# A change to a kernel

A Trainium2 kernel in raw Bass. Each change is traced through the code before it is run; then its result is given, and at the end why.

## The inputs

From the reference program:

~~~python
kernel_name = 'mk_xattn_ffn_d1_seqx_r4_b8bc81'
~~~

The reference program's inputs, by name, type and shape:

~~~text
x: float32 [8, 112, 1024]
ctx_4096: float32 [8, 375, 1024]
L0_xattn_Wq: float32 [1024, 4096]
L0_xattn_Wk: float32 [1024, 512]
L0_xattn_Wv: float32 [1024, 512]
L0_xattn_Wo: float32 [4096, 1024]
L0_ffn_gate_w: float32 [1024, 8]
L0_ffn_up_w: float32 [1024, 2048]
L0_ffn_down_w: float32 [2048, 1024]
L0_ffn_fc1_w: float32 [1024, 512]
L0_ffn_fc2_w: float32 [512, 1024]
L0_ffn_expert_w: float32 [512, 512]
L0_ffn_ln_gamma: float32 [1024]
L0_ffn_ln_beta: float32 [1024]
~~~

## The kernel

This version passes the check below. Parts that the changes do not touch are left out, as marked.

~~~python
from contextlib import ExitStack
import concourse.bass as bass
from concourse import mybir
F32 = mybir.dt.float32
F32R = mybir.dt.float32r
ALU = mybir.AluOpType
ACT = mybir.ActivationFunctionType
AX = mybir.AxisListType
P = 128
B, SQ, HID = 8, 112, 1024
SC = 375
NH, NKV, D = 32, 4, 128
G = NH // NKV
INT, LAT, NE = 2048, 512, 8
KEYS = SC + SQ
KP = 488
KT = KP // 4
ROWS = B * SQ
RT = ROWS // P
PARTS = ((0, 4 * P), (4 * P, ROWS))
NK = HID // P
QC = G * SQ
QT = QC // P
QH = QC // 2
SLAB = NK * P
SCALE = float(D) ** -0.5
XT_STORED = 16 * NK * 4
FREE = 16
EPS = 1e-5
T_Q = 0
T_WO = T_Q + NH
T_FC1 = T_WO + NKV * NK
T_EXP = T_FC1 + LAT // P
T_FC2 = T_EXP + LAT // P // 2
T_FFN = T_FC2 + HID // P // 2
N_SLABS = T_FFN + 4 * NK
EDGE = 4
SLAB_AT = (2 * list(range(EDGE)) + list(range(EDGE, NH - EDGE)) + 2 * list(range(NH - EDGE, NH))
# ... lines 39 to 42 left out
P_WO = P_Q3 + 2 * EDGE
P_SEG2 = P_WO + (NKV - 1) * NK
P_FC1 = P_SEG2 + 2 * NK
P_EXP = P_FC1 + 2 * (LAT // P)
P_FC2 = P_EXP + LAT // P // 2
P_FFN = P_FC2 + HID // P // 2
P_SEG3 = P_FFN + 3 * NK
N_POS = P_SEG3 + 2 * NK
assert N_POS == len(SLAB_AT)
def both(what, r):
    return [(what, r, 0), (what, r, 1)]
def weave(products, between):
    return [g for j, p in enumerate(products) for g in [p] + between.get(j, [])]
# ... lines 56 to 76 left out
C_KV = C_Q3 + len(SEG_Q3)
C_WO = C_KV + 8 * B
C_SEG2 = C_WO + (NKV - 1) * 2 * NK
C_FFN = C_SEG2 + len(SEG2)
C_SEG3 = C_FFN + 3 * 2 * NK
WITH_HI = ("ln", "q", "n", "fc1", "exp")
def hi_before(segment, start):
    out = [start]
    for g in segment:
        out.append(out[-1] + (g[0] in WITH_HI))
    return out
# ... lines 88 to 90 left out
H_KV = H_Q3[-1]
H_SEG2 = hi_before(SEG2, H_KV + 8 * B)
H_FFN = H_SEG2[-1]
L_FFN = 2 * (LAT // P)
def xattn_ffn(nc, x, ctxT, slabs, wkv, gate, gamma, beta, out):
    with ExitStack() as top:
        def sb(name, cols, dt=F32):
            return top.enter_context(nc.sbuf_tensor(name, [P, cols], dt))
        def sem(name):
            return top.enter_context(nc.semaphore(name))
        def sems(name, n):
            return [sem(f"{name}{j}") for j in range(n)]
        def dram(name, shape):
            return nc.dram_tensor(name, shape, F32).ap()
# ... lines 105 to 111 left out
        RA = sb("act_region", 2 * 2 * NK * KP, F32R)
        RB = sb("mid_region", 16384, F32R)
        RC = sb("slab_split", 4 * SLAB, F32R)
        RD = sb("small_region", 2048, F32R)
        RAW = sb("slab_raw", 2 * SLAB)
        FB = sb("tile_region", 4096)
        YR = sb("y_region", NK * ROWS)
# ... lines 119 to 122 left out
        def part(t, at, n):
            return t[:, at:at + n]
        def rows_hl(region, tiles):
            views, at_ = [], 0
            for first, end in PARTS:
                n = tiles * (end - first)
                views.append([part(region, at_ + l * n, n).rearrange("p (k n) -> p k n", k=tiles) for l in range(2)])
                at_ += 2 * n
            return views
        XT = rows_hl(RA, NK)
        AT = [part(RA, l * NK * ROWS, NK * ROWS).rearrange("p (g n) -> p g n", g=G) for l in range(2)]
        HT = [[part(RA, (2 * j + l) * NK * KP, NK * KP).rearrange("p (k n) -> p k n", k=NK)
               for l in range(2)] for j in range(2)]
        IN = rows_hl(RA, NK)
        PIECE = 2 * 512
        WKV = [[part(RB, (2 * j + l) * PIECE, PIECE) for l in range(2)] for j in range(8)]
        at = 0
        QB = [part(RB, at + s * 2 * QC, 2 * QC) for s in range(2)]
        at += 4 * QC
        KB = [part(RB, at + s * 2 * KP, 2 * KP) for s in range(2)]
        at += 4 * KP
        VB = [part(RB, at + s * 8 * D, 8 * D) for s in range(2)]
        assert at + 16 * D <= 8 * PIECE
        PT = [part(RB, 8 * PIECE + l * 4 * QC, 4 * QC).rearrange("p (t n) -> p t n", t=4) for l in range(2)]
        X2 = rows_hl(RB, NK)
        WS = [[part(RC, (2 * s + l) * SLAB, SLAB) for l in range(2)] for s in range(2)]
        KVST = [[part(RD, (2 * s + l) * 512, 512) for l in range(2)] for s in range(2)]
        QSTV = [part(RD, s * 1024, 1024).rearrange("p (l n) -> p l n", l=2) for s in range(2)]
        KVSTV = QSTV
        GT = [part(RD, l * NK * P, NK * P).rearrange("p (k n) -> p k n", k=NK) for l in range(2)]
        RAWS = [part(RAW, s * SLAB, SLAB) for s in range(2)]
        PRAW = [part(FB, j * PIECE, PIECE) for j in range(2)]
        CRAW = part(FB, 0, NK * SC).rearrange("p (k n) -> p k n", k=NK)
        PR = [part(FB, i * KP, KP) for i in range(QT)]
        XIN = [part(FB, s * HID, HID) for s in range(2)]
        XN = part(FB, 2 * HID, HID)
        BETA = part(FB, 3 * HID, HID)
        RWREP = part(FB, 0, ROWS).rearrange("p (r n) -> p r n", r=RT)
        RWB = part(FB, HID, ROWS)
        LGT = part(FB, 2 * HID, ROWS)
        RELU = part(FB, 3 * HID, 512)
        SQT = part(FB, 3 * HID + 512, 512)
        GAMMA = part(FB, 0, HID)
        XB = [part(FB, (1 + s) * HID, HID) for s in range(2)]
        CEN = part(FB, 3 * HID, HID)
        X7 = YR[:, :].rearrange("p (r n) -> p r n", r=RT)
        Y = YR[:, :].rearrange("p (k n) -> p k n", k=NK)
# ... lines 170 to 172 left out
        rs = small[:, 40:40 + RT]
        negmax = small[:, 48:48 + QT]
        rowsum = small[:, 56:56 + QT]
        rrow = small[:, 64:64 + QT]
        rw = small[:, 72:72 + RT]
        lg = small[:, 80:80 + RT * NE]
        top8 = small[:, 144:144 + RT * NE]
        bank = [top.enter_context(nc.psum_tensor(f"bank{j}", [P, 512], F32)) for j in range(8)]
        GB = [bank[7], bank[3], bank[4], bank[5]]
        SB, AV = bank[0:3], bank[5:7]
        order = [GB[(C_WO + j) % 4] for j in range(4)]
        LAST_USE = [j for j in range(4) if order[j] is not bank[5]]
        TB = [order[j] for j in LAST_USE]
        LAST_USE.append([j for j in range(4) if order[j] is bank[5]][0])
        RING = [0, 1, 2, 0, 1, 2, 1]
        FREED_BY = [4 - QT, 0, 0, 1, 2, 3, 5]
        def gb(c):
            return GB[c % 4]
# ... lines 191 to 230 left out
        s_av = sem("av_done")
        s_avh = sem("av_hi")
        s_avl = sem("av_lo")
        s_zero = sem("y_zeroed")
        s_gz = sem("gate_zeroed")
# ... lines 236 to 242 left out
        def f32(ap):
            return ap.bitcast(F32)
        def piece(j, l):
            return RB[:, bass.ds((2 * j + l) * PIECE, PIECE)]
        def row_tile(xt, l, r, h):
            return xt[r // 4][l][:, 4 * h:4 * h + 4, (r % 4) * P:(r % 4 + 1) * P]
        @block.sync
        def _(sp):
            def load_slab(p, s, slab):
                sp.wait_ge(s_wlo, p - 1)
                sp.dma_start(RAWS[s], slabs[slab]).then_inc(s_raw[s], 16)
            def next_slab(p):
                if p + 2 < N_POS:
                    load_slab(p + 2, p % 2, SLAB_AT[p + 2])
            def next_slabs(p0, n):
                assert SLAB_AT[p0 + 2:p0 + n + 2] == list(range(SLAB_AT[p0 + 2], SLAB_AT[p0 + 2] + n))
                with sp.Fori(0, n // 2) as i:
                    for s in range(2):
                        load_slab(p0 + 2 + 2 * i + s, s, SLAB_AT[p0 + 2] + 2 * i + s)
# ... lines 262 to 268 left out
            def store_q(kv, g, h, c, slot):
                sp.wait_ge(s_ev, c + 1)
                first, end = PARTS[h]
                sp.dma_start(q_d[kv, :, :, g, first:end],
                             f32(QSTV[slot][:, :, 0:end - first])).then_inc(s_qst[slot], 16)
            def store_q_of(segment, c0, p):
                for j, g in enumerate(segment):
                    if g[0] == "q" and g[1] == p:
                        store_q(g[2] // G, g[2] % G, g[3], c0 + j, g[1] % 2)
            next_slab(0)
# ... lines 279 to 282 left out
            def q_position(p, s, m_hi, m_lo, c):
                load_slab(p + 2, s, p + 2 - EDGE)
                for h in range(2):
                    store_q(m_hi, m_lo, h, c + h, h)
            def q_heads(kv, first, n):
                for g in range(first, first + n):
                    m = kv * G + g
                    q_position(m + EDGE, g % 2, kv, g, C_Q2 + 2 * (m - EDGE))
# ... lines 291 to 299 left out
            def latents(b, j):
                for l in range(2):
                    sp.dma_start(f32(HT[j][l][:, :, SC:KEYS]), xt_d[:, l, :, bass.ds(b * SQ, SQ)]).then_inc(s_lat[j], 16)
# ... lines 303 to 330 left out
            def load_qk(kv, b, n, s):
                for l in range(2):
                    sp.dma_start(f32(QB[s])[:, l * QC:(l + 1) * QC].rearrange("p (g c) -> p g c", g=G),
                                 q_d[kv, :, l, :, bass.ds(b * SQ, SQ)]).then_inc(s_qk[s], 16)
                sp.dma_start(f32(KB[s]), k_f[n]).then_inc(s_qk[s], 16)
            def load_v(n, s):
                sp.dma_start(f32(VB[s])[0:KT, :], v_f[n]).then_inc(s_v[s], 16)
# ... lines 338 to 351 left out
            def next_qk(kv, b, n, s):
                sp.wait_ge(s_s, QT * n)
                load_qk(kv, b, n + 1, s)
            def this_v(n, s):
                sp.wait_ge(s_av, 2 * (n - 1))
                load_v(n, s)
            def first_steps(kv):
                with sp.Fori(0, 2) as i:
                    for j in range(2):
                        n = kv * B + 2 + 2 * i + j
                        next_qk(kv, 3 + 2 * i + j, n, 1 - j)
                        this_v(n, j)
# ... lines 364 to 377 left out
            for n in range(NKV * B - 2, NKV * B):
                if n + 1 < NKV * B:
                    next_qk(NKV - 1, B - 1, n, (n + 1) % 2)
                this_v(n, n % 2)
            sp.wait_ge(s_t, QT * NKV * B)
            sp.dma_start(BETA, beta.partition_broadcast(P)).then_inc(s_misc, 16)
            sp.dma_start(gate_raw[:, :], gate).then_inc(s_misc, 16)
# ... lines 385 to 387 left out
            for g in SEG2:
                if g[0] in ("wo", "fc1", "exp", "fc2") and g[1] != seen:
                    seen = g[1]
                    next_slab(seen)
                if g[0] == "n" and g[2] == 1:
                    r = g[1]
                    sp.wait_ge(s_x2b, r + 1)
                    sp.dma_start(x2_d[r * P:(r + 1) * P, :], XIN[r % 2]).then_inc(s_x2st[r % 2], 16)
                if g[0] == "y" and g[2] == 1 and 1 <= g[1] < RT - 1:
                    r = g[1] - 1
                    sp.wait_ge(s_x2st[r % 2], 16 * (r // 2 + 1))
# ... lines 399 to 406 left out
            for g in SEG3:
                if g[0] == "down":
                    next_slab(g[1])
                if g[0] == "z" and g[2] == 1:
                    r, s = g[1], g[1] % 2
                    sp.wait_ge(s_o, r + 1)
# ... lines 413 to 419 left out
        def _(pool):
# ... lines 421 to 427 left out
            def slab_lo(p, s):
                pool.wait_ge(s_whi, p + 1)
                pool.tensor_tensor(WS[s][1], RAWS[s], f32(WS[s][0]), ALU.subtract).then_inc(s_wlo, 1)
            def slabs_lo(p0, n):
                with pool.Fori(0, n // 2) as i:
                    for j in range(2):
                        slab_lo(p0 + 2 * i + j, 1 - j)
            def zero_pad(j):
                for l in range(2):
                    pool.memset(f32(HT[j][l][:, :, KEYS:KP]), 0.0).then_inc(s_pad, 1)
            def ctx_lo(b, j):
                pool.wait_ge(s_chi, b + 1)
                pool.tensor_tensor(HT[j][1][:, :, 0:SC], CRAW, f32(HT[j][0][:, :, 0:SC]),
                                   ALU.subtract).then_inc(s_clo, 1)
# ... lines 442 to 456 left out
            pool.wait_ge(s_ev, C_SEG1 + len(SEG1))
            pool.memset(YR[:, :], 0.0).then_inc(s_zero, 1)
            pool.wait_ge(s_clo, B)
            pool.memset(FB[:, 0:QT * KP].rearrange("p (i c) -> p i c", i=QT)[:, :, KEYS:KP], 0.0).then_inc(s_zero, 1)
            def p_normalise(n):
                for i in range(QT):
                    pool.wait_ge(s_rec, QT * n + i + 1)
                    pool.tensor_tensor(PR[i], PR[i], rrow[:, i:i + 1].broadcast_to([P, KP]),
                                       ALU.mult).then_inc(s_pn, 1)
            p_normalise(0)
            for s in range(2):
                pool.wait_ge(s_kvst[s], FREE + 16 * B * (2 + 4))
            pool.memset(f32(RD[:, :]), 0.0).then_inc(s_gz, 1)
            with pool.Fori(0, NKV - 1) as kv:
                with pool.Fori(0, B) as i:
                    p_normalise(kv * B + i + 1)
                slabs_lo(P_WO + 1 + kv * NK, NK)
            with pool.Fori(0, B - 1) as i:
                p_normalise((NKV - 1) * B + i + 1)
            pool.wait_ge(s_misc, 32)
            seen = -1
            for g in SEG2:
                if g[0] in ("wo", "fc1", "exp", "fc2") and g[1] != seen:
                    seen = g[1]
                    slab_lo(seen + 1, (seen + 1) % 2)
                if g[0] == "y" and g[2] == 1:
                    r = g[1]
                    pool.wait_ge(s_xn, RT + r + 1)
                    pool.tensor_tensor(XIN[r % 2], XIN[r % 2], BETA, ALU.add).then_inc(s_x2b, 1)
            slabs_lo(P_FFN + 1, N_POS - P_FFN - 2)
            slab_lo(N_POS - 1, 1)
        @block.scalar
        def _(act):
            def slab_hi(p, s, c):
                act.wait_ge(s_raw[s], 8 * p + 16 - 8 * s)
                act.wait_ge(s_mm, c)
                act.activation(WS[s][0], RAWS[s], ACT.Copy).then_inc(s_whi, 1)
            def next_hi(p0, n, c0):
                with act.Fori(0, n // 2) as i:
                    for s in range(2):
                        slab_hi(p0 + 1 + 2 * i + s, 1 - s, c0 + 4 * i + 2 * s)
            def hi(c, dst, src, scale=1.0):
                act.wait_ge(s_mm, c + 1)
                act.activation(dst, src, ACT.Copy, scale=scale).then_inc(s_hi, 1)
            def sqrt_var(r, n):
                act.wait_ge(s_agg, n + 1)
                act.activation(sd[:, r:r + 1], mv[:, r, 1:2], ACT.Sqrt, bias=eps_ap).then_inc(s_sd, 1)
            def rows_hi(xt, r, h, c):
                hi(c, row_tile(xt, 0, r, h), gb(c)[:, :].rearrange("p (k n) -> p k n", k=4))
            def q_hi(c, c_static, h, slot, freed):
                act.wait_ge(s_qst[slot], FREE + freed)
                n = PARTS[h][1] - PARTS[h][0]
                hi(c, QSTV[slot][:, 0, 0:n], gb(c_static)[:, 0:n], SCALE)
            eps_ap = small[:, 208:209]
            act.wait_ge(s_link, 1)
            seen = -1
            for r in range(2):
                sqrt_var(r, r)
            for j, g in enumerate(SEG1):
                c = C_SEG1 + j
                if g[0] == "ln":
                    _, r, h = g
                    if h == 0 and r + 2 < RT:
                        sqrt_var(r + 2, r + 2)
                    rows_hi(XT, r, h, c)
                    if r == 2 and h == 1:
                        slab_hi(0, 0, c)
                else:
                    _, p, m, h = g
                    slab_hi(p + 1, (p + 1) % 2, c)
                    q_hi(c, c, h, p % 2, 16 * (p // 2))
            def q_positions(i):
                for s in range(2):
                    c = C_Q2 + 4 * i + 2 * s
                    slab_hi(P_Q2 + 2 * i + s + 1, 1 - s, c)
                    for h in range(2):
                        q_hi(c + h, C_Q2 + 2 * s + h, h, h, 16 * EDGE + 32 * i + 16 * s)
            def q_with_piece(i, j, more):
                k = 2 * i + j
                act.wait_ge(s_piece[j], 16 * (i + 1))
                act.activation(piece(k, 0), PRAW[j], ACT.Copy).then_inc(s_phi, 1)
                for h, (first, end) in enumerate(PARTS):
                    for l in range(2):
                        act.dma_start(xt_d[:, l, k, first:end], f32(XT[h][l][:, k, :])).then_inc(s_xt, 16)
                q_positions(k)
                if more:
                    act.wait_ge(s_plo, k + 1)
                    act.dma_start(PRAW[j], wkv[k + 2]).then_inc(s_piece[j], 16)
            act.wait_ge(s_ev, C_Q2)
            with act.Fori(0, NK // 2 - 1) as i:
                for j in range(2):
                    q_with_piece(i, j, True)
            for j in range(2):
                q_with_piece(NK // 2 - 1, j, False)
            with act.Fori(NK, (NH - 2 * EDGE) // 2) as i:
                q_positions(i)
            def ctx_hi(b, j, c):
                act.wait_ge(s_ctx, 16 * (b + 1))
                act.wait_ge(s_mm, c)
                act.activation(HT[j][0][:, :, 0:SC], CRAW, ACT.Copy).then_inc(s_chi, 1)
            for j, g in enumerate(SEG_Q3):
                _, p, m, h = g
                c = C_Q3 + j
                slab_hi(p + 1, (p + 1) % 2, c)
                if j == EDGE:
                    act.wait_ge(s_xt, XT_STORED)
                    ctx_hi(0, 0, c)
                q_hi(c, c, h, p % 2, 16 * (NH - EDGE + (j // 2)))
            def kv_hi(b, j, before, more):
                if more:
                    ctx_hi(b + 1, 1 - j, C_KV + 8 * b)
                for u in range(8):
                    s, c = u % 2, C_KV + u
                    p, n = (P, KP) if u < 4 else (KT, 512)
                    act.wait_ge(s_kvst[s], FREE + before + [0, 0, 16, 16, 32, 32, 64, 64][u])
                    hi(C_KV + 8 * b + u, KVST[s][0][0:p, 0:n], gb(c)[0:p, 0:n])
            for s in range(2):
                act.wait_ge(s_qst[s], FREE + 16 * NH)
            with act.Fori(0, B // 2 - 1) as i:
                for j in range(2):
                    kv_hi(2 * i + j, j, (2 * i + j) * 96, True)
            kv_hi(B - 2, 0, (B - 2) * 96, True)
            kv_hi(B - 1, 1, (B - 1) * 96, False)
            def exp(n, i):
                act.wait_ge(s_max, QT * n + i + 1)
                act.activation(PR[i][:, 0:KEYS], SB[RING[i]][:, 0:KEYS], ACT.Exp, bias=negmax[:, i:i + 1],
                               accum_out=rowsum[:, i:i + 1]).then_inc(s_exp, 1)
            def av_hi(n, b, a):
                act.wait_ge(s_av, 2 * n + a + 1)
                act.activation(AT[0][:, 4 * a:4 * a + 4, bass.ds(b * SQ, SQ)],
                               AV[a][:, 0:QH].rearrange("p (g n) -> p g n", g=4), ACT.Copy).then_inc(s_avh, 1)
            def attention(n, b, scores, av, pending=True):
                for i in range(QT):
                    if av:
                        act.wait_ge(s_t, QT * (n - 1) + i + 1)
                        act.activation(PT[0][0:KT, :, i * P:(i + 1) * P],
                                       TB[RING[i]][0:KT, :].rearrange("p (t n) -> p t n", t=4),
                                       ACT.Copy).then_inc(s_pth, 1)
                    if scores and i >= 1:
                        exp(n, i - 1)
                    if av and pending and i == 3:
                        av_hi(n - 2, b - 1, 1)
                if scores:
                    exp(n, QT - 1)
                if av:
                    av_hi(n - 1, b, 0)
            act.wait_ge(s_zero, 2)
            attention(0, 0, True, False)
            with act.Fori(0, NKV - 1) as kv:
                attention(kv * B + 1, 0, True, True, False)
                with act.Fori(1, B) as b:
                    attention(kv * B + b + 1, b, True, True)
                av_hi(kv * B + B - 1, B - 1, 1)
                next_hi(P_WO + kv * NK, NK, C_WO + kv * 2 * NK)
            attention((NKV - 1) * B + 1, 0, True, True, False)
            with act.Fori(1, B - 1) as b:
                attention((NKV - 1) * B + b + 1, b, True, True)
            attention(NKV * B, B - 1, False, True)
            av_hi(NKV * B - 1, B - 1, 1)
            act.wait_ge(s_misc, 32)
            act.wait_ge(s_gz, 1)
            act.activation(GT[0][:, :, 0:NE], gate_raw[:, :].rearrange("p (k e) -> p k e", k=NK),
                           ACT.Copy).then_inc(s_phi, 1)
            seen = -1
            for j, g in enumerate(SEG2):
                c, what = C_SEG2 + j, g[0]
                if what in ("wo", "fc1", "exp", "fc2") and g[1] != seen:
                    seen = g[1]
                    slab_hi(seen + 1, (seen + 1) % 2, c)
                if what == "y" and g[2] == 1:
                    sqrt_var(g[1], RT + g[1])
                if what == "n":
                    rows_hi(X2, g[1], g[2], c)
                if what == "fc1":
                    n = PARTS[g[3]][1] - PARTS[g[3]][0]
                    hi(c, IN[g[3]][0][:, g[2], :], gb(c)[:, 0:n])
                if what == "exp":
                    n = PARTS[g[3]][1] - PARTS[g[3]][0]
                    act.wait_ge(s_ev, c + 1)
                    act.activation(IN[g[3]][0][:, 4 + g[2], :], SQT[:, 0:n], ACT.Copy).then_inc(s_hi, 1)
            def up(p0, c0):
                with act.Fori(0, NK // 2) as i:
                    for s in range(2):
                        m = 2 * i + s
                        slab_hi(p0 + 1 + m, 1 - s, c0 + 2 * m)
                        for h, (first, end) in enumerate(PARTS):
                            c, n = c0 + 2 * m + h, end - first
                            act.wait_ge(s_mm, c + 1)
                            act.activation(RELU[:, 0:n], gb(C_FFN + 2 * s + h)[:, 0:n], ACT.Relu).then_inc(s_relu, 1)
                            act.wait_ge(s_ev, c + 1)
                            act.activation(IN[h][0][:, m, :], SQT[:, 0:n], ACT.Copy).then_inc(s_hi, 1)
            up(P_FFN, C_FFN)
            next_hi(P_FFN + NK, NK, C_FFN + 2 * NK)
            up(P_FFN + 2 * NK, C_FFN + 4 * NK)
            for j, g in enumerate(SEG3):
                if g[0] == "down" and g[1] + 1 < N_POS:
                    slab_hi(g[1] + 1, (g[1] + 1) % 2, C_SEG3 + j)
                if g[0] == "z" and g[2] == 1:
                    sqrt_var(g[1], 2 * RT + g[1])
        @block.vector
        def _(dve):
            chain = [0]
            def link(ins):
                chain[0] += 1
                ins.then_inc(s_link, 1)
                dve.wait_ge(s_link, chain[0])
            def lo(c, h, dst, src, hi_of):
                dve.wait_ge(s_hi, h + 1)
                dve.tensor_tensor(dst, src, f32(hi_of), ALU.subtract).then_inc(s_ev, 1)
            def rows_lo(xt, r, h, c, nh):
                lo(c, nh, row_tile(xt, 1, r, h), gb(c)[:, :].rearrange("p (k n) -> p k n", k=4), row_tile(xt, 0, r, h))
            def mean_var(r, n, halves):
                for h in range(2):
                    ins = dve.bn_stats(stats[:, 6 * h:6 * h + 6], halves[h])
                link(ins)
                dve.bn_aggr(mv[:, r, :], stats).then_inc(s_agg, 1)
                dve.wait_ge(s_agg, n + 1)
            def reciprocal_sd(r, n):
                dve.wait_ge(s_sd, n + 1)
                link(dve.reciprocal(rs[:, r:r + 1], sd[:, r:r + 1]))
            def normalise(r, n, dst, src):
                reciprocal_sd(r, n)
                dve.tensor_scalar(dst, src, mv[:, r, 0:1], rs[:, r:r + 1], ALU.subtract, ALU.mult).then_inc(s_xn, 1)
            link(dve.memset(small[:, 208:209], EPS))
            def q_lo(nh, c_static, h, slot):
                n = PARTS[h][1] - PARTS[h][0]
                dve.wait_ge(s_hi, nh + 1)
                dve.scalar_tensor_tensor(out=QSTV[slot][:, 1, 0:n], in0=gb(c_static)[:, 0:n], scalar=SCALE,
                                         in1=f32(QSTV[slot][:, 0, 0:n]), op0=ALU.mult, op1=ALU.subtract).then_inc(s_ev, 1)
            def x_stats(r):
                dve.wait_ge(s_x[r], 16)
                mean_var(r, r, [X7[:, r, 0:512], X7[:, r, 512:1024]])
            for r in range(2):
                x_stats(r)
            normalise(0, 0, X7[:, 0, :], X7[:, 0, :])
            for j, g in enumerate(SEG1):
                c = C_SEG1 + j
                if g[0] == "ln":
                    _, r, h = g
                    if h == 0:
                        if r + 2 < RT:
                            x_stats(r + 2)
                        if r + 1 < RT:
                            normalise(r + 1, r + 1, X7[:, r + 1, :], X7[:, r + 1, :])
                    rows_lo(XT, r, h, c, H_SEG1[j])
                else:
                    _, p, m, h = g
                    q_lo(H_SEG1[j], c, h, p % 2)
            def q_positions(i):
                for s in range(2):
                    for h in range(2):
                        q_lo(H_Q2 + 4 * i + 2 * s + h, C_Q2 + 2 * s + h, h, h)
            with dve.Fori(0, NK // 2) as i:
                for j in range(2):
                    k = 2 * i + j
                    dve.wait_ge(s_phi, k + 1)
                    dve.tensor_tensor(piece(k, 1), PRAW[j], f32(piece(k, 0)), ALU.subtract).then_inc(s_plo, 1)
                    q_positions(k)
            with dve.Fori(NK, (NH - 2 * EDGE) // 2) as i:
                q_positions(i)
            for j, g in enumerate(SEG_Q3):
                q_lo(H_Q3[j], C_Q3 + j, g[3], g[1] % 2)
            with dve.Fori(0, B) as b:
                for u in range(8):
                    s = u % 2
                    p, n = (P, KP) if u < 4 else (KT, 512)
                    lo(None, H_KV + 8 * b + u, KVST[s][1][0:p, 0:n], gb(C_KV + u)[0:p, 0:n], KVST[s][0][0:p, 0:n])
            def reciprocal_sum(n, i):
                dve.wait_ge(s_exp, QT * n + i + 1)
                dve.reciprocal(rrow[:, i:i + 1], rowsum[:, i:i + 1]).then_inc(s_rec, 1)
            def max_of(n, i):
                dve.wait_ge(s_s, QT * n + i + 1)
                dve.reduce_max(negmax[:, i:i + 1], SB[RING[i]][:, 0:KEYS], AX.X, negate=True).then_inc(s_max, 1)
            def av_lo(n, b, a):
                dve.wait_ge(s_avh, 2 * n + a + 1)
                at_ = (slice(None), slice(4 * a, 4 * a + 4), bass.ds(b * SQ, SQ))
                dve.tensor_tensor(AT[1][at_], AV[a][:, 0:QH].rearrange("p (g n) -> p g n", g=4),
                                  f32(AT[0][at_]), ALU.subtract).then_inc(s_avl, 1)
            def attention(n, b, scores, av, pending=True):
                for i in range(QT):
                    if scores and i >= 1:
                        max_of(n, i - 1)
                    if av:
                        dve.wait_ge(s_pth, QT * (n - 1) + i + 1)
                        cols = slice(i * P, (i + 1) * P)
                        dve.tensor_tensor(PT[1][0:KT, :, cols], TB[RING[i]][0:KT, :].rearrange("p (t n) -> p t n", t=4),
                                          f32(PT[0][0:KT, :, cols]), ALU.subtract).then_inc(s_ptl, 1)
                    if av and pending and i == 3:
                        av_lo(n - 2, b - 1, 1)
                    if scores and i >= 3:
                        reciprocal_sum(n, i - 3)
                if scores:
                    max_of(n, QT - 1)
                    for i in range(QT - 3, QT):
                        reciprocal_sum(n, i)
                if av:
                    av_lo(n - 1, b, 0)
            def add_to_y(c, c_static, m, h):
                dve.wait_ge(s_mm, c + 1)
                cols = slice(*PARTS[h])
                dve.tensor_tensor(Y[:, m, cols], Y[:, m, cols], gb(c_static)[:, 0:PARTS[h][1] - PARTS[h][0]],
                                  ALU.add).then_inc(s_ev, 1)
            def y_slabs(c0, c_static):
                with dve.Fori(0, NK // 2) as i:
                    for s in range(2):
                        for h in range(2):
                            add_to_y(c0 + 4 * i + 2 * s + h, c_static + 2 * s + h, 2 * i + s, h)
            dve.wait_ge(s_zero, 2)
            attention(0, 0, True, False)
            with dve.Fori(0, NKV - 1) as kv:
                attention(kv * B + 1, 0, True, True, False)
                with dve.Fori(1, B) as b:
                    attention(kv * B + b + 1, b, True, True)
                av_lo(kv * B + B - 1, B - 1, 1)
                y_slabs(C_WO + kv * 2 * NK, C_WO)
            attention((NKV - 1) * B + 1, 0, True, True, False)
            with dve.Fori(1, B - 1) as b:
                attention((NKV - 1) * B + b + 1, b, True, True)
            attention(NKV * B, B - 1, False, True)
            av_lo(NKV * B - 1, B - 1, 1)
            dve.wait_ge(s_phi, 9)
            dve.tensor_tensor(GT[1][:, :, 0:NE], gate_raw[:, :].rearrange("p (k e) -> p k e", k=NK),
                              f32(GT[0][:, :, 0:NE]), ALU.subtract).then_inc(s_gs, 1)
            def x2_tile(c, r, h):
                cols = slice(512 * h, 512 * h + 512)
                dve.wait_ge(s_mm, c + 1)
                if h == 0:
                    dve.wait_ge(s_xin[r % 2], 16 * (r // 2 + 1))
                dve.tensor_tensor(XIN[r % 2][:, cols], XIN[r % 2][:, cols], gb(c)[:, :], ALU.add).then_inc(s_ev, 1)
                if h == 1:
                    dve.wait_ge(s_ev, c + 1)
                    mean_var(r, RT + r, [XIN[r % 2][:, 0:512], XIN[r % 2][:, 512:1024]])
                    normalise(r, RT + r, XN, XIN[r % 2])
            def routing_weights(c):
                dve.tensor_copy(lg, gb(c)[:, 0:RT * NE]).then_inc(s_ev, 1)
                dve.wait_ge(s_ev, c + 1)
                for r in range(RT):
                    ins = dve.max(top8[:, r * NE:(r + 1) * NE], lg[:, r * NE:(r + 1) * NE])
                link(ins)
                best = top8.rearrange("p (r e) -> p r e", e=NE)
                link(dve.tensor_tensor(rw.rearrange("p (r e) -> p r e", e=1), best[:, :, 0:1], best[:, :, 1:2], ALU.add))
                for s in range(2):
                    dve.wait_ge(s_x2st[s], 16 * ((RT + 1 - s) // 2))
                for r in range(RT):
                    dve.tensor_scalar(RWREP[:, r, :], ones[:, :], rw[:, r:r + 1], None, ALU.mult).then_inc(s_rw, 1)
            n_lo = 0
            for j, g in enumerate(SEG2):
                c, what = C_SEG2 + j, g[0]
                if len(g) == 4:
                    h, n, cols = g[3], PARTS[g[3]][1] - PARTS[g[3]][0], slice(*PARTS[g[3]])
                if what == "wo":
                    add_to_y(c, c, g[2], h)
                elif what == "y":
                    x2_tile(c, g[1], g[2])
                elif what == "n":
                    rows_lo(X2, g[1], g[2], c, H_SEG2[j])
                elif what == "fc1":
                    lo(c, H_SEG2[j], IN[h][1][:, g[2], :], gb(c)[:, 0:n], IN[h][0][:, g[2], :])
                elif what == "logit":
                    dve.wait_ge(s_mm, c + 1)
                    dve.tensor_copy(LGT[0:NE, cols], gb(c)[0:NE, 0:n]).then_inc(s_ev, 1)
                elif what == "logitT":
                    dve.wait_ge(s_mm, c + 1)
                    routing_weights(c)
                elif what == "routing":
                    cols = slice(*PARTS[g[1]])
                    dve.wait_ge(s_mm, c + 1)
                    dve.tensor_copy(RWB[:, cols], gb(c)[:, 0:cols.stop - cols.start]).then_inc(s_ev, 1)
                elif what == "exp":
                    dve.wait_ge(s_mm, c + 1)
                    dve.wait_ge(s_ev, c)
                    if n_lo:
                        dve.wait_ge(s_lo, n_lo)
                    dve.tensor_tensor(SQT[:, 0:n], gb(c)[:, 0:n], RWB[:, cols], ALU.mult).then_inc(s_ev, 1)
                    dve.wait_ge(s_hi, H_SEG2[j] + 1)
                    dve.tensor_tensor(IN[h][1][:, 4 + g[2], :], SQT[:, 0:n], f32(IN[h][0][:, 4 + g[2], :]),
                                      ALU.subtract).then_inc(s_lo, 1)
                    n_lo += 1
                elif what == "fc2":
                    dve.wait_ge(s_mm, c + 1)
                    dve.tensor_copy(Y[:, g[2], cols], gb(c)[:, 0:n]).then_inc(s_ev, 1)
            def up(f):
                with dve.Fori(0, NK // 2) as i:
                    for s in range(2):
                        for h, (first, end) in enumerate(PARTS):
                            n, w = f * 2 * NK + 4 * i + 2 * s + h, end - first
                            dve.wait_ge(s_lo, L_FFN + n)
                            dve.wait_ge(s_relu, n + 1)
                            dve.scalar_tensor_tensor(out=SQT[:, 0:w], in0=gb(C_FFN + 2 * s + h)[:, 0:w], scalar=0.0,
                                                     in1=RELU[:, 0:w], op0=ALU.max, op1=ALU.mult).then_inc(s_ev, 1)
                            dve.wait_ge(s_hi, H_FFN + n + 1)
                            dve.tensor_tensor(IN[h][1][:, 2 * i + s, :], SQT[:, 0:w], f32(IN[h][0][:, 2 * i + s, :]),
                                              ALU.subtract).then_inc(s_lo, 1)
            up(0)
            y_slabs(C_FFN + 2 * NK, C_FFN)
            up(1)
            dve.wait_ge(s_gamma, 16)
            def last_layernorm(c, r):
                s = r % 2
                dve.wait_ge(s_mm, c + 2)
                mean_var(r, 2 * RT + r, [gb(c)[:, :], gb(c + 1)[:, :]])
                reciprocal_sd(r, 2 * RT + r)
                if r >= 1:
                    dve.wait_ge(s_o, r)
                for h in range(2):
                    cols = slice(512 * h, 512 * h + 512)
                    dve.scalar_tensor_tensor(out=CEN[:, cols], in0=gb(c + h)[:, :], scalar=mv[:, r, 0:1],
                                             in1=GAMMA[:, cols], op0=ALU.subtract, op1=ALU.mult).then_inc(s_ev, 1)
                dve.wait_ge(s_ev, c + 2)
                dve.wait_ge(s_xin[s], 16 * ((RT + 1 - s) // 2 + r // 2 + 1))
                dve.scalar_tensor_tensor(out=XB[s], in0=CEN, scalar=rs[:, r:r + 1], in1=XB[s],
                                         op0=ALU.mult, op1=ALU.add).then_inc(s_o, 1)
            for j, g in enumerate(SEG3):
                c = C_SEG3 + j
                if g[0] == "down":
                    add_to_y(c, c, g[2], g[3])
                elif g[2] == 0:
                    last_layernorm(c, g[1])
        @block.tensor
        def _(pe):
            def bank_free(c):
                pe.wait_ge(s_ev, c - 3)
            def three(out_ap, w, a, first, last):
                pe.matmul(out_ap, w[0], a[0], start=first, stop=False)
                pe.matmul(out_ap, w[0], a[1], start=False, stop=False)
                return pe.matmul(out_ap, w[1], a[0], start=False, stop=last)
            def product(s, acts, h, k0, nk, w0, c, c_static):
                bank_free(c)
                n = PARTS[h][1] - PARTS[h][0]
                for k in range(nk):
                    w = [WS[s][l][:, (w0 + k) * P:(w0 + k + 1) * P] for l in range(2)]
                    last = three(gb(c_static)[:, 0:n], w, [acts(l, k0 + k, h) for l in range(2)], k == 0, k == nk - 1)
                last.then_inc(s_mm, 1)
            def of_parts(tiles):
                return lambda l, k, h: tiles[h][l][:, k, :]
            def of_attention(l, k, h):
                return AT[l][:, k, PARTS[h][0]:PARTS[h][1]]
            seen = [-1]
            def slab_split(p):
                if seen[0] != p:
                    seen[0] = p
                    pe.wait_ge(s_wlo, p + 1)
            def transposes(c, src):
                if c >= 4:
                    bank_free(c)
                for k in range(4):
                    last = pe.transpose(gb(c)[:, k * P:(k + 1) * P], src(k), ident[:, :])
                last.then_inc(s_mm, 1)
            pe.wait_ge(s_const, 3)
            for j, g in enumerate(SEG1):
                c = C_SEG1 + j
                if g[0] == "ln":
                    _, r, h = g
                    if h == 0:
                        pe.wait_ge(s_xn, r + 1)
                    transposes(c, lambda k: X7[:, r, (4 * h + k) * P:(4 * h + k + 1) * P])
                else:
                    _, p, m, h = g
                    if m == 0:
                        pe.wait_ge(s_ev, 8 if h == 0 else c)
# ... lines 917 to 927 left out
            def wkv(which, k, l, first, n):
                return WKV[which * 4 + k // 2][l][:, (k % 2) * 512 + first:(k % 2) * 512 + first + n]
            with pe.Fori(0, B // 2) as i:
                for j in range(2):
# ... lines 932 to 935 left out
                    for u in range(8):
                        bank_free(C_KV + 8 * b + u)
                        dst = gb(C_KV + u)
                        for k in range(NK):
                            if u < 4:
                                last = three(dst[:, 0:KP], [wkv(0, k, l, u * D, D) for l in range(2)],
                                             [HT[j][l][:, k, :] for l in range(2)], k == 0, k == NK - 1)
                            else:
                                last = three(dst[0:KT, :], [HT[j][l][:, k, (u - 4) * KT:(u - 3) * KT] for l in range(2)],
                                             [wkv(1, k, l, 0, 512) for l in range(2)], k == 0, k == NK - 1)
                        last.then_inc(s_mm, 1)
            def av(s, a, ts):
                for t in ts:
                    last = three(AV[a][:, 0:QH],
                                 [VB[s][0:KT, (l * 4 + t) * D:(l * 4 + t + 1) * D] for l in range(2)],
                                 [PT[l][0:KT, t, a * QH:(a + 1) * QH] for l in range(2)], t == 0, t == 3)
                return last
            def av_first(n, s, ts, pending):
                if ts[0] == 0:
                    pe.wait_ge(s_v[s], loads_of_v(n, s))
                    pe.wait_ge(s_ptl, QT * n + 4)
                    pe.wait_ge(s_avl, 2 * n if pending else 1 + 2 * n)
                last = av(s, 0, ts)
                if ts[-1] == 3:
                    last.then_inc(s_av, 1)
            def av_second(n, s, ts):
                if ts[0] == 0:
                    pe.wait_ge(s_ptl, QT * (n + 1))
                    pe.wait_ge(s_avl, 1 + 2 * n)
                last = av(s, 1, ts)
                if ts[-1] == 3:
                    last.then_inc(s_av, 1)
            def attention(n, s, scores, with_av, ev=None, pending=True):
                for i in range(QT):
                    if with_av:
                        pe.wait_ge(s_pn, QT * (n - 1) + i + 1)
                        if i < 3 and ev is not None:
                            pe.wait_ge(s_ev, ev - 3 + LAST_USE[i])
                        if i >= 3 or pending:
                            pe.wait_ge(s_ptl, QT * (n - 1) + FREED_BY[i])
                        for t in range(4):
                            last = pe.transpose(TB[RING[i]][0:KT, t * P:(t + 1) * P], PR[i][:, t * KT:(t + 1) * KT],
                                                ident[:, :])
                        last.then_inc(s_t, 1)
                    if scores:
                        if i == 0:
                            pe.wait_ge(s_qk[s], 24 * (n + 1) if s == 1 else 24 * (n + 2))
                        if i >= 3 or with_av:
                            pe.wait_ge(s_exp, QT * n + FREED_BY[i])
                        three(SB[RING[i]][:, 0:KP], [QB[s][:, l * QC + i * P:l * QC + (i + 1) * P] for l in range(2)],
                              [KB[s][:, l * KP:(l + 1) * KP] for l in range(2)], True, True).then_inc(s_s, 1)
                    if with_av and pending and i in (0, 2):
                        av_second(n - 2, s, [i, i + 1])
                    if with_av and i in (4, 6):
                        if i == 4 and ev is not None:
                            pe.wait_ge(s_ev, ev - 3 + LAST_USE[3])
                        av_first(n - 1, 1 - s, [i - 4, i - 3], pending)
            def loads_of_v(n, s):
                return 8 * (n + 2) if s == 0 else 8 * (n + 1)
# ... lines 995 to 1018 left out
            for j, g in enumerate(SEG2):
# ... lines 1020 to 1036 left out
                elif what == "logit":
# ... lines 1038 to 1040 left out
                    for k in range(NK):
                        last = three(gb(c)[:, 0:PARTS[g[3]][1] - PARTS[g[3]][0]], [GT[l][:, k, :] for l in range(2)],
                                     [X2[g[3]][l][:, k, :] for l in range(2)], k == 0, k == NK - 1)
                    last.then_inc(s_mm, 1)
                elif what == "logitT":
                    bank_free(c)
                    pe.wait_ge(s_ev, ev_of["logit", 1])
                    for r in range(RT):
                        last = pe.transpose(gb(c)[:, r * NE:(r + 1) * NE], LGT[0:NE, r * P:(r + 1) * P],
                                            ident[0:NE, 0:NE])
                    last.then_inc(s_mm, 1)
                elif what == "routing":
                    bank_free(c)
                    tiles = (range(0, 4), range(4, RT))[g[1]]
                    pe.wait_ge(s_rw, tiles[-1] + 1)
                    for r in tiles:
                        last = pe.transpose(gb(c)[:, (r % 4) * P:(r % 4 + 1) * P], RWREP[:, r, :], ident[:, :])
                    last.then_inc(s_mm, 1)
                elif what == "exp":
                    pe.wait_ge(s_ev, ev_of["fc1", g[3]])
# ... lines 1061 to 1068 left out
            def layer(p0, c0, tiles, ready):
                with pe.Fori(0, NK // 2) as i:
                    for s in range(2):
                        m = 2 * i + s
                        pe.wait_ge(s_wlo, p0 + m + 1)
                        for h in range(2):
                            if ready is not None:
                                pe.wait_ge(s_lo, ready - 1 + h)
                            product(s, of_parts(tiles), h, 0, NK, 0, c0 + 2 * m + h, C_FFN + 2 * s + h)
# ... lines 1078 to 1091 left out
def kernel(x, ctx_4096, L0_xattn_Wq, L0_xattn_Wk, L0_xattn_Wv, L0_xattn_Wo, L0_ffn_gate_w, L0_ffn_up_w,
# ... lines 1093 to 1097 left out
    def tiles(w, nk, per):
        w = np.asarray(w)
        k, m = w.shape
        a = w.reshape(k // (nk * P), nk, P, m // (per * P), per, P)
        return a.transpose(0, 3, 2, 4, 1, 5).reshape(-1, P, per * nk * P)
# ... lines 1103 to 1116 left out
    for name, a in laid.items():
        a = np.ascontiguousarray(a)
        arrays[f"in_{name}"] = a
        args.append(nc.dram_tensor(f"in_{name}", a.shape, mb.dt.from_np(a.dtype), kind="ExternalInput").ap())
    args.append(nc.dram_tensor("out", (ROWS, HID), mb.dt.float32, kind="ExternalOutput").ap())
# ... lines 1122 to 1125 left out
~~~

## The check

Each version is built for the chip and then run in the instruction-level simulator with its race detector on. The run must end, and the outputs must be finite and agree with the reference within bounds. A version can fail by a data race, a semaphore race, a deadlock, NaN or inf, wrong values, a read of memory that it has not written, or a refusal by the build. The simulator fills memory that was never written with NaN and refuses most reads of bytes that still belong to an earlier tile.

## Change 1, to the kernel above

~~~diff
--- before.py
+++ after.py
@@ -594,25 +594,25 @@
                                        ACT.Copy).then_inc(s_pth, 1)
                     if scores and i >= 1:
                         exp(n, i - 1)
-                    if av and pending and i == 3:
-                        av_hi(n - 2, b - 1, 1)
+                    if av and pending and i in (0, 3):
+                        av_hi(n - 2, b - 1, i // 3)
                 if scores:
                     exp(n, QT - 1)
-                if av:
-                    av_hi(n - 1, b, 0)
             act.wait_ge(s_zero, 2)
             attention(0, 0, True, False)
             with act.Fori(0, NKV - 1) as kv:
                 attention(kv * B + 1, 0, True, True, False)
                 with act.Fori(1, B) as b:
                     attention(kv * B + b + 1, b, True, True)
-                av_hi(kv * B + B - 1, B - 1, 1)
+                for a in range(2):
+                    av_hi(kv * B + B - 1, B - 1, a)
                 next_hi(P_WO + kv * NK, NK, C_WO + kv * 2 * NK)
             attention((NKV - 1) * B + 1, 0, True, True, False)
             with act.Fori(1, B - 1) as b:
                 attention((NKV - 1) * B + b + 1, b, True, True)
             attention(NKV * B, B - 1, False, True)
-            av_hi(NKV * B - 1, B - 1, 1)
+            for a in range(2):
+                av_hi(NKV * B - 1, B - 1, a)
             act.wait_ge(s_misc, 32)
             act.wait_ge(s_gz, 1)
             act.activation(GT[0][:, :, 0:NE], gate_raw[:, :].rearrange("p (k e) -> p k e", k=NK),
@@ -741,16 +741,15 @@
                         cols = slice(i * P, (i + 1) * P)
                         dve.tensor_tensor(PT[1][0:KT, :, cols], TB[RING[i]][0:KT, :].rearrange("p (t n) -> p t n", t=4),
                                           f32(PT[0][0:KT, :, cols]), ALU.subtract).then_inc(s_ptl, 1)
-                    if av and pending and i == 3:
-                        av_lo(n - 2, b - 1, 1)
+                    if av and i == 0:
+                        for last in range(QT - 3, QT):
+                            reciprocal_sum(n - 1, last)
                     if scores and i >= 3:
                         reciprocal_sum(n, i - 3)
+                    if av and pending and i in (0, 3):
+                        av_lo(n - 2, b - 1, i // 3)
                 if scores:
                     max_of(n, QT - 1)
-                    for i in range(QT - 3, QT):
-                        reciprocal_sum(n, i)
-                if av:
-                    av_lo(n - 1, b, 0)
             def add_to_y(c, c_static, m, h):
                 dve.wait_ge(s_mm, c + 1)
                 cols = slice(*PARTS[h])
@@ -767,13 +766,15 @@
                 attention(kv * B + 1, 0, True, True, False)
                 with dve.Fori(1, B) as b:
                     attention(kv * B + b + 1, b, True, True)
-                av_lo(kv * B + B - 1, B - 1, 1)
+                for a in range(2):
+                    av_lo(kv * B + B - 1, B - 1, a)
                 y_slabs(C_WO + kv * 2 * NK, C_WO)
             attention((NKV - 1) * B + 1, 0, True, True, False)
             with dve.Fori(1, B - 1) as b:
                 attention((NKV - 1) * B + b + 1, b, True, True)
             attention(NKV * B, B - 1, False, True)
-            av_lo(NKV * B - 1, B - 1, 1)
+            for a in range(2):
+                av_lo(NKV * B - 1, B - 1, a)
             dve.wait_ge(s_phi, 9)
             dve.tensor_tensor(GT[1][:, :, 0:NE], gate_raw[:, :].rearrange("p (k e) -> p k e", k=NK),
                               f32(GT[0][:, :, 0:NE]), ALU.subtract).then_inc(s_gs, 1)
~~~

### Trace

1. Hunks in diff order.
 - Scalar `attention`: `av_hi(n - 1, b, 0)` leaves the end of a step; `av_hi(n - 2, b - 1, i // 3)` now runs at i = 0 (a = 0) and i = 3 (a = 1). Touches `AV[0]` (bank 5), `AT[0]`, `s_av`, `s_avh`.
 - Scalar, after each kv loop and after the last step: `av_hi` for a = 0 and 1 instead of a = 1 only.
 - Vector `attention`: the last three `reciprocal_sum` calls leave the end of step n and run in the next step with `av`, at i == 0, as `reciprocal_sum(n - 1, last)`. Touches `rowsum`, `rrow`, `s_exp`, `s_rec`. `av_lo` a = 0 moves like `av_hi`.
 - Vector, after the kv loop and after the last step: both halves of `av_lo`.

2. Sizes. G = 32 / 4 = 8, QC = 8 * 112 = 896, QT = 7, B = 8, NK = 8, NKV = 4. `range(QT - 3, QT)` is 4, 5, 6. Inside the loop `if scores and i >= 3` gives rows 0 to 3. Each scores step therefore yields 4 increments of `s_rec` in the step and 3 in the following `av` step.

3. Index check of the moved `av_hi` / `av_lo`. The old a = 0 copy in step n = 1 was for product 0, column block b = 0. Now step 1 (`pending` False) does none. Step 2 (b = 1) does (0, 0, 0) at i = 0 and (0, 0, 1) at i = 3. Step 8 (b = 7) does (6, 6, 0) and (6, 6, 1). After the loop come (7, 7, 0) and (7, 7, 1). Increments still arrive as 2n + 1, then 2n + 2, in sequence. No product is lost.

4. Question: can bank 5 be overwritten before the late read? `av_first(n - 1)` runs at PE i = 4 of step n behind `pe.wait_ge(s_avl, 2 * n if pending else 1 + 2 * n)`, that is 2(n - 1) when pending. For product 0 the unpended form asks for 1, before any printed `av_lo` can run; so the passing kernel must raise `s_avl` once in lines that are left out. With that extra count, 2(n - 1) means `av_lo(n - 2, ·, 0)` has completed. That call is now at Vector i = 0 of step n. It depends on the first transpose of step n (through `s_pth`) and on `av_first` of step n - 1, both earlier on PE than i = 4. The bank is protected and this wait can be met.

5. Question: do the late reciprocals read an overwritten `rowsum`? `exp(n, 4)` rewrites column 4 at Scalar i = 5 of step n. By then Scalar has passed `act.wait_ge(s_t, QT * (n - 1) + i + 1)` for i = 4. That transpose waited on `s_pn`, the Pool multiply waited on `s_rec`, and so the reciprocal of (n - 1, 4) completed first. The same chain covers rows 5 and 6. Closed by the `s_rec` / `s_pn` / `s_t` chain.

6. Question: does `max_of(n, i)` overwrite `negmax` before `exp(n - 1, i)` has read it? The old order waited on `s_exp` for all of n - 1 before step n. Now `reciprocal_sum(n - 1, 6)` waits for 7(n - 1) + 7 at i = 0, and the first `max_of(n, 0)` is at i = 1. Ordered.

7. Ordinary steps, deadlock test. In step 2, Vector i = 0 first needs `s_pth` >= 8, hence transpose 0 of n - 1 = 1, hence `s_pn` >= 8, hence `s_rec` >= 8: row 0 of step 1, issued in step 1 at i = 3. Then reciprocals of rows 4 to 6 wait for `s_exp` >= 14, which Scalar reached at the end of step 1. PE's transpose 4 needs `s_pn` >= 12, supplied after these. Steps 2 to 8 within one kv can advance.

8. The kv boundary. Vector after step n = 8 (kv = 0, b = 7, scores True) runs `av_lo` twice and then `y_slabs(C_WO + kv * 2 * NK, C_WO)`; only afterwards does `attention(kv * B + 1, 0, True, True, False)` for kv = 1, n = 9, reach i == 0 and `reciprocal_sum(8, 4..6)`. At the end of step 8, `s_rec` is 7 * 8 + 4 = 60. Formerly it was 63 before `y_slabs`.

9. Pool in the same place: `p_normalise(kv * B + i + 1)` for i = 0..7 ends with n = 8, and only then `slabs_lo(P_WO + 1 + kv * NK, NK)`. In `p_normalise(8)`, row 4 waits `pool.wait_ge(s_rec, QT * n + i + 1)` = 61. The only printed increment of `s_rec` is in `reciprocal_sum`. Pool stands at 60 until Vector reaches step 9.

10. Does Vector get there? Step 9's i = 0 first waits `s_pth` >= 7 * 8 + 1 = 57, from Scalar's step 9. Scalar must first finish `next_hi(P_WO + kv * NK, NK, ...)`, which splits slabs P_WO + 1 to P_WO + 8. `slab_hi` waits on `s_raw` for each. Slab P_WO + 3 is loaded by `load_slab` after `sp.wait_ge(s_wlo, p - 1)` = P_WO + 2, meaning the low half of slab P_WO + 1 is done. That is the first slab of the `slabs_lo` behind Pool's stuck wait. So Scalar cannot finish `next_hi`.

11. The cycle: Pool waits for `s_rec` 61 from Vector's step 9; that step waits for `s_pth` 57 from Scalar's step 9; Scalar waits in `next_hi` for a raw slab; Sync waits for `s_wlo` from Pool. Vector's `y_slabs` adds a second block, since it waits on `s_mm` for 16 products, and products of slab P_WO + 1 need its low half (the PE calls there are left out, but the cycle through Scalar does not need them). Could queue reordering help? The Trainium skill's PSUM page states that the ScalarE, VectorE and GpSimdE queues are strict FIFO, so none of these waits is passed over.

12. Last step: after step n = 32 (`scores` False), reciprocals of 31 run at its i = 0, and Pool's last normalise needs nothing later. That end would be sound, but it is not reached.

13. Weighing: bank 5, `rowsum`, `negmax` and the indices hold. The reciprocals deferred past `y_slabs` and `next_hi` close a cycle at the first kv boundary on every schedule, with no earlier race found. The forecast is a deadlock with `s_rec` at 60 and Pool waiting for 61.

Verdict before the run: it deadlocks (chance of passing: 3 in 100).

### Result

The version deadlocked.

~~~text
DeadlockException: Deadlock detected!
simulate(): machine quiescent with 6 timeline(s) still parked — deadlock:
  Core 0: PL waits for DVE, DVE waits for PE, PE waits for PL.
  The program has branches, so an instruction said to be still to come may never run.
  Core 0: PL is stuck at I-1307 (TensorTensor, kernel.py:464): reciprocal_done (Sem151) is 60 and must be >= 61. DVE I-3299 (Reciprocal, kernel.py:726) adds 1 on each pass of its loop, and DVE is stuck in that loop at I-9089; 30 more instructions would add to it.
  Core 0: DVE is stuck at I-9089 (FusedRegOps, just before kernel.py:756): group_done (Sem136) is 144 and must be >= 145. PE I-6204 (Matmult, kernel.py:883) adds 1 on each pass of its loop, and PE is stuck in that loop at I-6242; 126 more instructions would add to it.
  Core 0: PE is stuck at I-6242 (EventSemaphore, just before kernel.py:881): slab_lo (Sem142) is 41 and must be >= 42. PL I-1334 (TensorTensor, kernel.py:430) would add 1, but comes 10 instructions after I-1307, where PL is stuck; 34 more instructions would add to it.
  Core 0: SP is stuck at I-8981 (FusedRegOps, just before kernel.py:253): slab_lo (Sem142) is 41 and must be >= 42. PL I-1334 (TensorTensor, kernel.py:430) would add 1, but comes 10 instructions after I-1307, where PL is stuck; 34 more instructions would add to it.
  Core 0: ACT is stuck at I-9043 (FusedRegOps, just before kernel.py:493): slab_loaded1 (Sem108) is 336 and must be >= 352. SP I-893 (DMACopy, kernel.py:253) would add 16, but comes 1 instruction after I-8981, where SP is stuck; 23 more instructions would add to it.
~~~

## Trying a fix

Steps 8 and 9 found it: PL's `reciprocal_done` 60 against 61 is `s_rec` at row 4 of n = 8, stranded behind `y_slabs`. DVE's 144 against 145 and PE's `slab_lo` 41 against 42 close the cycle through the block that step 11 called second.

~~~diff
--- before.py
+++ after.py
@@ -742,5 +742,5 @@
                         dve.tensor_tensor(PT[1][0:KT, :, cols], TB[RING[i]][0:KT, :].rearrange("p (t n) -> p t n", t=4),
                                           f32(PT[0][0:KT, :, cols]), ALU.subtract).then_inc(s_ptl, 1)
-                    if av and i == 0:
+                    if av and pending and i == 0:
                         for last in range(QT - 3, QT):
                             reciprocal_sum(n - 1, last)
@@ -763,8 +763,12 @@
             dve.wait_ge(s_zero, 2)
             attention(0, 0, True, False)
+            for last in range(QT - 3, QT):
+                reciprocal_sum(0, last)
             with dve.Fori(0, NKV - 1) as kv:
                 attention(kv * B + 1, 0, True, True, False)
                 with dve.Fori(1, B) as b:
                     attention(kv * B + b + 1, b, True, True)
+                for last in range(QT - 3, QT):
+                    reciprocal_sum(kv * B + B, last)
                 for a in range(2):
                     av_lo(kv * B + B - 1, B - 1, a)
~~~

`s_rec` reaches 63 before the first `y_slabs`, so Pool leaves `p_normalise(8)` and starts `slabs_lo`. Rows 4 to 6 of steps 0, 8, 16 and 24 are done outside `attention`; the `pending` test keeps steps 1, 9, 17 and 25 from repeating them, and the other steps still defer. Each step gives 7 increments. What remains is a fault past the first boundary, which the failed run never reached, likely in left-out waits on bank 5. Chance of passing: 88 in 100.

The patched version passed the check.

The run confirms that the three edits, in two hunks, together pass the check; it tests none alone, and the patched version was not run on a chip. The patch cures the fault. It gives up the deferral at steps 0, 8, 16 and 24; step 0 could keep it, as the failed run got past step 1. The doubt about bank 5 stated before that run was a guess at left-out lines, and no such fault appeared.

## Why change 1 failed

The deciding rule: an engine's queue is in order, so work behind an unmet wait cannot supply what another engine needs to reach the increment for that wait. It comes from the code and the strict FIFO statement of the Trainium skill's PSUM page, which step 11 names. Before the change, issuing all seven reciprocals within each scores step protected the boundary. A chip would hang too (not run).

The trace in hindsight. The forecast was right. Steps 8 to 11 decided it, and they hold. Step 11 takes the cycle through Scalar's `next_hi`; the message names the shorter one through PE, which step 11 gives as "a second block" and which is where Vector stands. Its remark that the PE calls are left out is settled: PE waits for `s_wlo` 42. Step 10's slab P_WO + 3 fits Scalar's wait: if P_WO + 2 = 42, then 8 * 43 + 16 - 8 = 352. Step 4 rests on one unprinted `s_avl` increment; the patched version ran through all the steps with no fault reported on bank 5. Step 12's end was not reached in the failing run; the patched version reached it and passed.

To carry over. When a software-pipelined tail is moved into the next loop step, check the loop's exit: whether the work issued between the last step and the next one, on any engine, depends on the deferred increments, directly or through what another engine has queued behind a wait for them.
